# Patch embedding, per-token attention and gated feed-forward for 64 images with text

A Trainium2 kernel in raw Bass, and a series of changes to it. Each change is traced through the code, then its result is given.

Every engine runs `body` over the same slots of 82 steps. `AT` gives each piece of work a step counted from its image's start, so up to six images are in flight, and `images` yields the image `n` and its parity `p`. A `Signal` counts completions on one semaphore: image `n` owns `per` counts, and a primed signal starts from a base of two images' counts. TensorE writes its products and transposes into eight PSUM banks, and `turn` makes it wait until the bank's previous job has been read. DMAs issued from SP load the image patches and text, carry `qkv` and the attention output through DRAM, and store the result.

## The inputs

The reference program's inputs, by name, type and shape:

~~~text
x: float32 [64, 3, 224, 224]
txt: float32 [64, 77, 256]
L0_tok_ln1_g: float32 [768]
L0_tok_ln1_b: float32 [768]
L0_tok_W: float32 [768, 256]
L0_tok_b: float32 [256]
L0_tok_ln2_g: float32 [256]
L0_tok_ln2_b: float32 [256]
L0_attn_Wq: float32 [256, 256]
L0_attn_bq: float32 [256]
L0_attn_Wk: float32 [256, 256]
L0_attn_bk: float32 [256]
L0_attn_Wv: float32 [256, 256]
L0_attn_bv: float32 [256]
L0_attn_Wo: float32 [256, 256]
L0_attn_bo: float32 [256]
L0_ffn_W_r: float32 [256, 256]
L0_ffn_W_k: float32 [256, 256]
L0_ffn_W_v: float32 [256, 256]
L0_ffn_mu_r: float32 [256]
L0_ffn_mu_k: float32 [256]
~~~

## The kernel

This version passes the check below. Parts that the changes do not touch are left out, as marked.

~~~python
from contextlib import ExitStack
import concourse.bass as bass
from concourse import mybir
F32 = mybir.dt.float32
F32R = mybir.dt.float32r
ALU = mybir.AluOpType
ACT = mybir.ActivationFunctionType
AX = mybir.AxisListType
IMAGES, CH, SIDE = 64, 3, 224
PS = 16
GRID = SIDE // PS
PATCHES = GRID * GRID
HALF = PS // 2
XROWS = 2 * CH * GRID
KCH = 2 * CH
PDIM = KCH * 128
TXT = 77
T = PATCHES + TXT
TP = T + 1
E = 256
HEADS, HD = 16, 16
TT = 91
TILES = T // TT
LASTP = PATCHES - 2 * TT
GT = 8
GROUPS = 36
TG = GT * GROUPS
ROWS = GROUPS // 4
PARTS = [(0, 12), (12, 24), (24, 36)]
OUTS = 4 + 3
AVW = GT * (HD + 1)
QKV = 3 * HD
NQ = HEADS * QKV // 2
EPS = 1e-5
SLOT = 82
AT = dict(
    load=349, xcols=[365, 409, 424], stats=[367, 368, 369, 370, 398, 412, 420], sums=439, x=[408, 423, 428],
    xh=[410, 428, 438], xl=[425, 434, 442], tok=[443, 445], yt=[448, 450], stat=444, statc=444, rstd1=452,
    txt=461, y=[452, 453, 454], yn=[453, 455, 456], st2=[454, 457, 458], mv2=460, rstd2=462, hg=[462, 463, 468],
    h=[466, 470, 471], st3=[469, 472, 473], mv3=475, rstd3=478, xn=[482, 483, 485], xt=[486, 487], xnh=[488, 489],
    xnl=[489, 490], hb=535, qkv=[492, 497, 499, 502, 503, 504], qb=[497, 498, 500, 505, 508, 509], qkv_out=[502,
    506, 514], qkv_in=[515, 519, 520], spread=[531, 533, 534, 540, 548, 550, 551, 552], s=[564, 567, 570],
    mx=[567, 574, 581], sub=[570, 577, 583], exp=[572, 583, 586], pt=[580, 588, 591], ptc=[587, 594, 600],
    av=[595, 599, 600], rec=[599, 601, 605], osb=[600, 604, 607], o_out=610, o_in=614, ont=[621, 622], onh=[623,
    625], onl=[628, 629], wo=[631, 639, 640], h2=[638, 643, 646], st4=[645, 647, 648], mv4=650, rstd4=655, z=[657,
    658, 662], zt=[664, 665], ztc=[666, 667], d=[669, 673], mix=[670, 676, 677, 679], mixh=[675, 677, 678, 690],
    mixl=[682, 683, 684, 694], k=[685, 686], kr=[691, 692], ksq=[697, 703], kah=[702, 709], kal=[705, 715],
    r=[702, 706, 724], rt=[706, 713, 725], val=[716, 723, 726], rv=[724, 739, 742], add=[736, 739, 777], out=[746,
    750, 790])
BANK = dict(
    x=[3, 0, 1], tok=[1, 3], stat=[4], y=[7, 4, 7], xt=[6, 2], qkv=[7, 1, 2, 7, 2, 5], s=[3, 4, 0], pt=[6, 7, 4],
    av=[3, 6, 7], ont=[2, 1], wo=[5, 4, 2], zt=[4, 1], k=[5, 2], r=[4, 4, 7], val=[0, 1, 5])
XCUT = [(0, 5), (5, 10), (10, 14)]
def images(slot, slot_parity, step, offset):
    if (step - offset) % SLOT == 0:
        back = (step - offset) // SLOT
        n = slot + back
        if not isinstance(slot, int) or 0 <= n < IMAGES:
            yield n, (slot_parity + back) % 2
class Signal:
    def __init__(self, ctx, nc, name, per, primed=False, unit=1):
        self.sem = ctx.enter_context(nc.semaphore(name))
        self.per, self.unit = per * unit, unit
        self.base = 2 * self.per if primed else 0
    def wait(self, eng, n, count):
        eng.wait_ge(self.sem, n * self.per + (self.base + count * self.unit))
    def done(self, ins):
        ins.then_inc(self.sem, self.unit)
        return ins
def fusion_kernel(nc, x, txt, ln1_g, ln1_b, tok_w, tok_b, ln2_g, ln2_b, wq, bq, wk, bk, wv, bv, wo, bo,
                  w_r, w_k, w_v, mu_r, mu_k, out):
    with ExitStack() as ctx:
        def sb(name, shape, dt=F32):
            return ctx.enter_context(nc.sbuf_tensor(name, shape, dt))
        def sig(name, per, primed=False, unit=1):
            return Signal(ctx, nc, name, per, primed, unit)
        ident = sb("ident", [128, 128])
        ones = sb("ones", [128, 128])
        rowmask = sb("rowmask", [XROWS, GRID])
        tokmask = sb("tokmask", [128, GT])
        g2b, b2b, c0b, bob = (sb(n, [128, E]) for n in ("g2b", "b2b", "c0b", "bob"))
        bqkv = sb("bqkv", [128, HEADS, QKV])
        mus = sb("mus", [128, 2, 2])
        small = sb("small", [128, 16])
        epst, minus, powt = (small[:, k:k + TILES] for k in (0, 4, 8))
        wtok = sb("wtok", [128, 2, KCH, E], F32R)
        wqkv = sb("wqkv", [128, 2, 2, HEADS * QKV], F32R)
        wmat = {n: sb(n, [128, 2, 2, E], F32R) for n in ("woT", "wrT", "wkfT", "wvfT")}
        xim = sb("xim", [XROWS, HALF * SIDE])
        xcols = sb("xcols", [XROWS, GRID * 128])
        xst = sb("xst", [XROWS, GRID, 6])
        xs = sb("xs", [XROWS, 2, GRID])
        xtmp = sb("xtmp", [XROWS, 2, GRID])
        xspread = sb("xspread", [XROWS, 2, GRID, GRID])
        xT = sb("xT", [128, 2, KCH * GRID, GRID], F32R)
        stat1 = sb("stat1", [TT, TILES, 2])
        var1 = sb("var1", [TT, 2, TILES])
        rstd1 = sb("rstd1", [TT, TILES])
        yT = sb("yT", [128, 2, PATCHES])
        bn2, bn3, bn4 = (sb(n, [TT, TILES, 6]) for n in ("bn2", "bn3", "bn4"))
        mv2, mv3, mv4 = (sb(n, [TT, TILES, 2]) for n in ("mv2", "mv3", "mv4"))
        ve2, ve3, ve4 = (sb(n, [TT, TILES]) for n in ("ve2", "ve3", "ve4"))
# ... lines 103 to 129 left out
        def bank(name):
            return ctx.enter_context(nc.psum_tensor(name, [128, 512], F32))
        banks = [bank(f"bank{i}") for i in range(8)]
        qkv_dram = nc.dram_tensor("qkv_dram", (TG, HEADS, QKV), F32, kind="Internal").ap()
        o_dram = nc.dram_tensor("o_dram", (HEADS, T, HD), F32, kind="Internal").ap()
        raw_in = ctx.enter_context(nc.semaphore("raw_in"))
        prep_pe = ctx.enter_context(nc.semaphore("prep_pe"))
        prep_dve = ctx.enter_context(nc.semaphore("prep_dve"))
        prep_pool = ctx.enter_context(nc.semaphore("prep_pool"))
        ready = ctx.enter_context(nc.semaphore("ready"))
        settled = ctx.enter_context(nc.semaphore("settled"))
        def settle(eng):
            eng.sem_inc(settled, 1)
        x_in = sig("x_in", 2, unit=16)
        txt_in = sig("txt_in", 1, unit=16)
        x_stats = sig("x_stats", 1, True)
        sums_pool = sig("sums_pool", 8, True)
        x_cols = sig("x_cols", 3, True)
        x_tr = sig("x_tr", 3, True)
        x_hi = sig("x_hi", 3)
        x_lo = sig("x_lo", 3)
        stat_pe = sig("stat_pe", 1, True)
        stat_sb = sig("stat_sb", 2)
        rstd1_pool = sig("rstd1_pool", 5, True)
        tok_pe = sig("tok_pe", 2, True)
        yT_sb = sig("yT_sb", 2)
        y_pe = sig("y_pe", 3, True)
        y_sb = sig("y_sb", 3, True)
        st2 = sig("st2", 3)
        mv2_sb = sig("mv2_sb", 3)
# ... lines 160 to 170 left out
        qkv_sb = sig("qkv_sb", 6, True)
        qkv_out = [sig(f"qkv_out{c}", 1, True, unit=16) for c in range(TILES)]
        qkv_in = sig("qkv_in", 3, True, unit=16)
        hb_sb = sig("hb_sb", 1, True)
        kvb_sb = sig("kvb_sb", 8, True)
# ... lines 176 to 183 left out
        o_sb = sig("o_sb", 3, True)
        o_out = sig("o_out", OUTS, True, unit=16)
        on_in = sig("on_in", 1, True, unit=16)
        on_pe = sig("on_pe", 2, True)
# ... lines 188 to 213 left out
        READ = dict(x=x_lo, tok=yT_sb, stat=stat_sb, y=y_sb, xt=xn_lo, qkv=qkv_sb, s=s_sub, pt=pt_sb, av=o_sb,
                    ont=on_lo, wo=h2_sb, zt=zT_sb, k=kr_sb, r=r_tanh, val=rv_sb)
        def step_of(kind, j):
            return AT[kind][j] if isinstance(AT[kind], list) else AT[kind]
        JOBS = sorted(((kind, j) for kind in BANK for j in range(len(BANK[kind]))), key=lambda job: step_of(*job) % SLOT)
        def place(kind, j):
            return banks[BANK[kind][j]]
        block = ctx.enter_context(nc.Block())
        offsets = [o for at in AT.values() for o in (at if isinstance(at, list) else [at])]
        FIRST = max(offsets) // SLOT + 1
        LAST = IMAGES + min(offsets) // SLOT
        LAST -= (LAST - FIRST) % 2
        END = IMAGES + max(offsets) // SLOT
        def slots(eng, body):
            for slot in range(min(offsets) // SLOT, FIRST):
                body(slot, slot % 2)
            with eng.Fori(0, (LAST - FIRST) // 2) as i:
                for u in range(2):
                    body(i * 2 + (FIRST + u), (FIRST + u) % 2)
            for slot in range(LAST, END):
                body(slot, slot % 2)
# ... lines 235 to 239 left out
        WEIGHTS = [wq, wk, wv, wo, w_r, w_k, w_v]
        rawsq = flat[:, 3584:3584 + 7 * 2 * E].rearrange("p (n a e) -> p n a e", n=7, a=2)
        DVE_TOK = KCH + 1 + KCH + 1 + KCH + 2
        RAWS = 4 + 2 + 7 + 2 + 7 + 1
        @block.sync
        def _(sp):
            with nc.allow_non_contiguous_dma(reason="small vectors, once"):
                for c in range(2):
                    sp.dma_start(lnt[:, 3 * c:3 * c + 3], ln1_g[384 * c:384 * c + 384].rearrange("(p c) -> p c", c=CH)).then_inc(raw_in, 16)
                    sp.dma_start(lnt[:, 6 + 3 * c:9 + 3 * c], ln1_b[384 * c:384 * c + 384].rearrange("(p c) -> p c", c=CH)).then_inc(raw_in, 16)
                for s, v in ((0, mu_k), (1, mu_r)):
                    sp.dma_start(mus[:, s, :], v.rearrange("(k p) -> p k", p=128)).then_inc(raw_in, 16)
                for dst, v in ((g2b[:, :], ln2_g), (b2b[:, :], ln2_b), (c0b[:, :], tok_b), (bob[:, :], bo),
                               (bnat[:, 0, :], bq), (bnat[:, 1, :], bk), (bnat[:, 2, :], bv)):
                    sp.dma_start(dst, v.rearrange("(a e) -> a e", a=1).broadcast_to((128, E))).then_inc(raw_in, 16)
            for half in range(2):
                sp.dma_start(raw[:, 3 * half:3 * half + 3, :],
                             tok_w[384 * half:384 * half + 384, :].rearrange("(p c) e -> p c e", c=CH)).then_inc(raw_in, 16)
            for n, w in enumerate(WEIGHTS):
                sp.dma_start(rawsq[:, n, :, :], w.rearrange("(a p) e -> p a e", p=128)).then_inc(raw_in, 16)
            sp.wait_ge(prep_pool, 1)
            sp.dma_start(qkv_dram[T:TG, :, :].rearrange("t i j -> t (i j)"), qkvt[0:TG - T, 0, :]).then_inc(raw_in, 16)
            def after(signal, n, count):
                signal.wait(sp, n, count)
                settle(sp)
            def body(slot, par):
                for s in range(SLOT):
                    for n, p in images(slot, par, s, AT["load"]):
                        after(x_cols, n - 1, 3)
                        after(x_stats, n - 1, 1)
                        for half in range(2):
                            src = x[bass.ds(n, 1), :, :, :].rearrange("b c (i r) w -> (b c i) (r w)", r=PS)
                            x_in.done(sp.dma_start(xim[half * 42:half * 42 + 42, :],
                                                   src[:, half * HALF * SIDE:(half + 1) * HALF * SIDE]))
                    for n, p in images(slot, par, s, AT["txt"]):
                        after(hb_sb, n - 1, 1)
                        after(xn_sb, n - 1, 3)
                        txt_in.done(sp.dma_start(h[LASTP:TT, 2, :], txt[bass.ds(n, 1), :, :].rearrange("b t e -> (b t) e")))
                    for c in range(TILES):
                        for n, p in images(slot, par, s, AT["qkv_out"][c]):
                            after(qkv_sb, n, 2 * c + 2)
                            if c == 0:
                                after(qkv_in, n - 1, 3)
                            qkv_out[c].done(sp.dma_start(qkv_dram[TT * c:TT * c + TT, :, :].rearrange("t i j -> t (i j)"), qkvt[:, c, :]))
                    for c in range(TILES):
                        for n, p in images(slot, par, s, AT["qkv_in"][c]):
                            g0, g1 = TT * c // GT, TT * (c + 1) // GT if c < 2 else GROUPS
                            after(qkv_out[c], n, 1)
                            if c == 0:
                                after(kvb_sb, n - 1, 8)
                                after(s_pe, n - 1, 3)
                            qkv_in.done(sp.dma_start(qkv[:, g0:g1, :], qkv_dram[GT * g0:GT * g1, :, :].rearrange("(g t) i j -> (t i) g j", t=GT)))
                    for n, p in images(slot, par, s, AT["o_out"]):
                        after(o_sb, n, 3)
                        after(on_in, n - 1, 1)
                        full = T // (4 * GT)
                        dst = o_dram[:, 0:4 * GT * full, :].rearrange("q (b j t) d -> q j b (t d)", b=full, j=4)
                        for j in range(4):
                            o_out.done(sp.dma_start(dst[:, j, :, :], osb[32 * j:32 * j + HEADS, 0:full, :]))
                        for j in range(OUTS - 4):
                            t0 = GT * (4 * full + j)
                            t1 = min(t0 + GT, T)
                            o_out.done(sp.dma_start(o_dram[:, t0:t1, :].rearrange("q t d -> q (t d)"),
                                                    osb[32 * j:32 * j + HEADS, full, 0:HD * (t1 - t0)]))
                    for n, p in images(slot, par, s, AT["o_in"]):
                        after(o_out, n, OUTS)
                        after(on_pe, n - 1, 2)
                        rows = o_dram.rearrange("q t d -> (q t d)").rearrange("(c p e) -> p c e", c=TILES, e=E)
                        on_in.done(sp.dma_start(on[:, :, :], rows))
                    for c in range(TILES):
                        for n, p in images(slot, par, s, AT["out"][c]):
                            after(out_sb, n, c + 1)
                            if c == 0:
                                after(out_dma, n - 1, 3)
                            o = out[bass.ds(n, 1), :, :].rearrange("b t e -> (b t) e")
                            out_dma.done(sp.dma_start(o[TT * c:TT * c + TT, :], h2[:, p, c, :]))
            slots(sp, body)
            out_dma.wait(sp, IMAGES - 1, 3)
            qkv_in.wait(sp, IMAGES - 1, 3)
            on_in.wait(sp, IMAGES - 1, 1)
        @block.gpsimd
        def _(pool):
            def prep(ins):
                ins.then_inc(prep_pool, 1)
# ... lines 324 to 352 left out
            def rsqrt(n, mv, ve, rs, done, nm=None):
                done.done(nc.gpsimd.tensor_tensor(ve[:, :], mv[:, :, 1], epst[0:TT, :], ALU.add))
                done.wait(pool, n, 1)
                done.done(nc.gpsimd.tensor_tensor(rs[:, :], ve[:, :], powt[0:TT, :], ALU.pow))
                if nm is not None:
                    done.done(nc.gpsimd.tensor_tensor(nm[:, :], mv[:, :, 0], minus[0:TT, :], ALU.mult))
                    done.wait(pool, n, 3)
                    done.done(nc.gpsimd.tensor_tensor(nm[:, :], nm[:, :], rs[:, :], ALU.mult))
            def body(slot, par):
                for s in range(SLOT):
                    for n, p in images(slot, par, s, AT["sums"]):
                        me, mo, ve, vo = (xst[:, :, k] for k in (1, 4, 2, 5))
                        x_stats.wait(pool, n, 1)
                        stat_pe.wait(pool, n - 1, 1)
                        sums_pool.done(nc.gpsimd.tensor_tensor(xs[:, 0, :], me, mo, ALU.add))
# ... lines 368 to 440 left out
        def _(dve):
            V = nc.vector
            count = [0]
            def prep(ins):
                ins.then_inc(prep_dve, 1)
                count[0] += 1
                return count[0]
# ... lines 448 to 488 left out
            def aggregate(n, c, bn, st, mv, mv_sb, rows=TT):
                st.wait(dve, n, c + 1)
                settle(dve)
                mv_sb.done(V.bn_aggr(mv[0:rows, c, :], bn[0:rows, c, :]))
            def body(slot, par):
                for s in range(SLOT):
# ... lines 495 to 508 left out
                            av_pe.wait(dve, n, part + 1)
                            rsum_sb.done(V.reciprocal(rsum[:, GT * r0:GT * r1].unsqueeze(2), val[:, :, HD:HD + 1]))
                        for n, p in images(slot, par, s, AT["osb"][part]):
                            av_pe.wait(dve, n, part + 1)
                            rsum_sb.wait(dve, n, part + 1)
                            o_out.wait(dve, n - 1, OUTS)
                            o_sb.done(V.tensor_tensor(osb[:, r0:r1, :].rearrange("p b (t d) -> p (b t) d", d=HD),
                                                      val[:, :, 0:HD],
                                                      rsum[:, GT * r0:GT * r1].unsqueeze(2).broadcast_to((128, GT * (r1 - r0), HD)), ALU.mult))
                    for k in range(7):
                        for n, p in images(slot, par, s, AT["stats"][k]):
                            if k == 0:
                                x_in.wait(dve, n, 2)
                                sums_pool.wait(dve, n - 1, 4)
                            for w in (2 * k, 2 * k + 1):
                                last = V.bn_stats(xst[:, w, :], xim[:, :].rearrange("p (r w) -> p r w", w=SIDE)[:, :, PS * w:PS * w + PS])
                            if k == 6:
                                x_stats.done(last)
                    for job, (w0, w1) in enumerate(XCUT):
                        for n, p in images(slot, par, s, AT["xl"][job]):
                            x_hi.wait(dve, n, job + 1)
                            src = place("x", job)[:, 0:XROWS * (w1 - w0)].rearrange("p (w j) -> p j w", j=XROWS)
                            x_lo.done(V.tensor_tensor(xT[:, 1, :, w0:w1], src, xT[:, 0, :, w0:w1].bitcast(F32), ALU.subtract))
                    for n, p in images(slot, par, s, AT["statc"]):
                        stat_pe.wait(dve, n, 1)
                        rstd1_pool.wait(dve, n - 1, 5)
                        src = place("stat", 0)
                        stat_sb.done(V.tensor_copy(stat1[:, 0:2, :], src[0:TT, 0:4].rearrange("p (c s) -> p c s", s=2)))
                        stat_sb.done(V.tensor_copy(stat1[0:LASTP, 2, :], src[0:LASTP, 4:6]))
                    for c in range(TILES):
                        rows = TT if c < 2 else LASTP
# ... lines 540 to 545 left out
                        for n, p in images(slot, par, s, AT["st2"][c]):
                            y_sb.wait(dve, n, c + 1)
                            st2.done(V.bn_stats(bn2[0:rows, c, :], yxn[0:rows, c, :]))
                        for n, p in images(slot, par, s, AT["mv2"]):
                            rs2_pool.wait(dve, n - 1, 2)
# ... lines 551 to 576 left out
                    for job in range(6):
                        for n, p in images(slot, par, s, AT["qb"][job]):
                            c, half = job // 2, job % 2
                            qkv_pe.wait(dve, n, job + 1)
                            if half == 0:
                                qkv_out[c].wait(dve, n - 1, 1)
# ... lines 583 to 617 left out
        def _(act):
            A = nc.scalar
            act.wait_ge(ready, 1)
            def body(slot, par):
                for s in range(SLOT):
                    for t in range(GT):
                        for n, p in images(slot, par, s, AT["spread"][t]):
                            if t == 0:
                                qkv_in.wait(act, n, 3)
                                av_pe.wait(act, n - 1, 3)
                            kvb_sb.done(A.activation(kvb[:, :, t, 0:2 * HD], qkv[:, :, HD:QKV], ACT.Copy, scale=tokmask[:, t:t + 1]))
                    for part, (g0, g1) in enumerate(PARTS):
                        r0, r1 = g0 // 4, g1 // 4
                        for n, p in images(slot, par, s, AT["exp"][part]):
                            s_sub.wait(act, n, part + 1)
                            p_exp.done(A.activation(probs[:, r0:r1, :, :], probs[:, r0:r1, :, :], ACT.Exp))
                        for n, p in images(slot, par, s, AT["ptc"][part]):
                            pt_pe.wait(act, n, part + 1)
                            av_pe.wait(act, n - 1, part + 1)
                            pt_sb.done(A.activation(probsT[:, r0:r1, :], place("pt", part)[:, 0:128 * (r1 - r0)], ACT.Copy))
                    for job, (w0, w1) in enumerate(XCUT):
                        for n, p in images(slot, par, s, AT["xcols"][job]):
                            if job == 0:
                                x_in.wait(act, n, 2)
                                x_tr.wait(act, n - 1, 3)
                            x_cols.done(A.activation(
                                xcols[:, 128 * w0:128 * w1].rearrange("p (w r q) -> p w r q", r=HALF, q=PS),
                                xim[:, :].rearrange("p (r w q) -> p w r q", r=HALF, q=PS)[:, w0:w1, :, :], ACT.Copy))
                        for n, p in images(slot, par, s, AT["xh"][job]):
                            x_tr.wait(act, n, job + 1)
                            if job == 0:
                                tok_pe.wait(act, n - 1, 2)
                            src = place("x", job)[:, 0:XROWS * (w1 - w0)].rearrange("p (w j) -> p j w", j=XROWS)
                            x_hi.done(A.activation(xT[:, 0, :, w0:w1], src, ACT.Copy))
                    for m in range(2):
                        for n, p in images(slot, par, s, AT["yt"][m]):
                            tok_pe.wait(act, n, m + 1)
                            y_pe.wait(act, n - 1, 3)
                            yT_sb.done(A.activation(yT[:, m, :], place("tok", m)[:, 0:PATCHES], ACT.Copy))
                    for c in range(TILES):
                        for n, p in images(slot, par, s, AT["xn"][c]):
# ... lines 659 to 664 left out
                    for k in range(2):
                        for n, p in images(slot, par, s, AT["xnh"][k]):
                            xn_pe.wait(act, n, k + 1)
                            qkv_pe.wait(act, n - 1, 6)
                            xn_hi.done(A.activation(xnT[:, 0, k, 0:T], place("xt", k)[:, 0:T], ACT.Copy))
                    for k in range(2):
                        for n, p in images(slot, par, s, AT["onh"][k]):
                            on_pe.wait(act, n, k + 1)
                            wo_pe.wait(act, n - 1, 3)
                            on_hi.done(A.activation(onT[:, 0, k, 0:T], place("ont", k)[:, 0:T], ACT.Copy))
                    for c in range(TILES):
                        for n, p in images(slot, par, s, AT["z"][c]):
# ... lines 677 to 706 left out
        def _(pe):
            mm, tr = nc.tensor.matmul, nc.tensor.transpose
            def product(psum, left, right):
                terms = [(a, b, k) for k in range(2) for a, b in ((0, 0), (0, 1), (1, 0))]
                for t, (a, b, k) in enumerate(terms):
                    last = mm(psum, left(a, k), right(b, k), start=t == 0, stop=t == len(terms) - 1)
                return last
            def turn(slot, kind, j):
                same = [job for job in JOBS if BANK[job[0]][job[1]] == BANK[kind][j]]
                at = same.index((kind, j)) - 1
                while True:
                    if at < 0:
                        at, slot = at + len(same), slot - 1
                    kind, j = same[at]
                    n = slot - step_of(kind, j) // SLOT
                    if not isinstance(slot, int) or 0 <= n < IMAGES:
                        return READ[kind].wait(pe, n, 2 if kind == "stat" else j + 1)
                    if slot < 0:
                        return
                    at -= 1
            pe.wait_ge(raw_in, RAWS * 16)
            pe.wait_ge(prep_pool, 6)
            pe.wait_ge(prep_dve, KCH)
            for ch in range(KCH):
                last = mm(banks[0][:, 0:E], c0rep[:, ch, :], raw[:, ch, :], start=ch == 0, stop=ch == KCH - 1)
            last.then_inc(prep_pe, 1)
            pe.wait_ge(prep_dve, 2 * KCH + 1)
            for ch in range(KCH):
                last = mm(banks[2][:, 0:E], ones[:, :], raw[:, ch, :], start=ch == 0, stop=ch == KCH - 1)
            last.then_inc(prep_pe, 1)
            for n in range(len(WEIGHTS)):
                if n >= 2:
                    pe.wait_ge(prep_dve, DVE_TOK + 4 * (n - 1))
                for k in range(2):
                    for a in range(2):
                        last = tr(banks[n % 2][:, E * k + 128 * a:E * k + 128 * a + 128], rawsq[:, n, a, 128 * k:128 * k + 128], ident[:, :])
                last.then_inc(prep_pe, 1)
            pe.wait_ge(ready, 1)
            def body(slot, par):
                for s in range(SLOT):
                    for part, (g0, g1) in enumerate(PARTS):
                        for n, p in images(slot, par, s, AT["s"][part]):
                            if part == 0:
                                kvb_sb.wait(pe, n, 8)
                            turn(slot, "s", part)
                            for g in range(g0, g1):
                                row, j = (g - g0) // 4, g % 4
                                last = mm(place("s", part)[32 * j:32 * j + 32, 128 * row:128 * row + 128], qkv[:, g, 0:2 * HD],
                                          kvb[:, g, :, 0:HD], start=True, stop=True)
                            s_pe.done(last)
                        for n, p in images(slot, par, s, AT["pt"][part]):
                            p_exp.wait(pe, n, part + 1)
                            turn(slot, "pt", part)
                            for row in range((g1 - g0) // 4):
                                last = tr(place("pt", part)[:, 128 * row:128 * row + 128],
                                          probs[:, g0 // 4 + row, :, :].rearrange("p t k -> p (t k)"), ident[:, :])
                            pt_pe.done(last)
                        for n, p in images(slot, par, s, AT["av"][part]):
                            pt_sb.wait(pe, n, part + 1)
                            turn(slot, "av", part)
                            for g in range(g0, g1):
                                row, j = (g - g0) // 4, g % 4
                                last = mm(place("av", part)[32 * j:32 * j + 32, AVW * row:AVW * row + AVW], probsT[:, g // 4, 32 * j:32 * j + 32],
                                          kvb[:, g, :, HD:2 * HD + 1], start=True, stop=True)
                            av_pe.done(last)
                    for job, (w0, w1) in enumerate(XCUT):
                        for n, p in images(slot, par, s, AT["x"][job]):
                            x_cols.wait(pe, n, job + 1)
                            turn(slot, "x", job)
                            for w in range(w0, w1):
                                last = tr(place("x", job)[:, XROWS * (w - w0):XROWS * (w - w0) + XROWS],
                                          xcols[:, 128 * w:128 * w + 128], ident[0:XROWS, 0:XROWS])
                            x_tr.done(last)
                    for m in range(2):
                        for n, p in images(slot, par, s, AT["tok"][m]):
                            x_lo.wait(pe, n, 3)
                            turn(slot, "tok", m)
                            terms = [(a, b, ch) for ch in range(KCH) for a, b in ((0, 0), (0, 1), (1, 0))]
                            for t, (a, b, ch) in enumerate(terms):
                                last = mm(place("tok", m)[:, 0:PATCHES], wtok[:, a, ch, 128 * m:128 * m + 128],
                                          xT[:, b, GRID * ch:GRID * ch + GRID, :], start=t == 0, stop=t == len(terms) - 1)
                            tok_pe.done(last)
                    for n, p in images(slot, par, s, AT["stat"]):
                        turn(slot, "stat", 0)
                        sums_pool.wait(pe, n, 8)
                        for c in range(TILES):
                            rows = TT if c < 2 else LASTP
                            for v in range(2):
                                last = mm(place("stat", 0)[0:rows, 2 * c + v:2 * c + v + 1],
                                          xspread[:, v, :, :].rearrange("p i w -> p (i w)")[:, TT * c:TT * c + rows],
                                          ones[0:XROWS, 0:1], start=True, stop=True)
                        stat_pe.done(last)
                    for c in range(TILES):
                        rows = TT if c < 2 else LASTP
                        for n, p in images(slot, par, s, AT["y"][c]):
                            yT_sb.wait(pe, n, 2)
                            turn(slot, "y", c)
                            for m in range(2):
                                last = tr(place("y", c)[0:rows, 128 * m:128 * m + 128], yT[:, m, TT * c:TT * c + rows], ident[:, :])
                            y_pe.done(last)
                    for k in range(2):
                        for n, p in images(slot, par, s, AT["xt"][k]):
                            xn_sb.wait(pe, n, 3)
                            turn(slot, "xt", k)
                            for c in range(TILES):
                                last = tr(place("xt", k)[:, TT * c:TT * c + TT], yxn[:, c, 128 * k:128 * k + 128], ident[0:TT, 0:TT])
                            xn_pe.done(last)
                    for job in range(6):
                        for n, p in images(slot, par, s, AT["qkv"][job]):
                            c, half = job // 2, job % 2
                            xn_lo.wait(pe, n, 2)
                            turn(slot, "qkv", job)
                            qkv_pe.done(product(place("qkv", job)[0:TT, 0:NQ], lambda a, k: xnT[:, a, k, TT * c:TT * c + TT],
                                                lambda b, k: wqkv[:, b, k, NQ * half:NQ * half + NQ]))
                    for k in range(2):
                        for n, p in images(slot, par, s, AT["ont"][k]):
                            on_in.wait(pe, n, 1)
                            turn(slot, "ont", k)
                            for c in range(TILES):
                                last = tr(place("ont", k)[:, TT * c:TT * c + TT], on[:, c, 128 * k:128 * k + 128], ident[0:TT, 0:TT])
                            on_pe.done(last)
                    for c in range(TILES):
                        for n, p in images(slot, par, s, AT["wo"][c]):
                            on_lo.wait(pe, n, 2)
                            turn(slot, "wo", c)
                            wo_pe.done(product(place("wo", c)[0:TT, 0:E], lambda a, k: onT[:, a, k, TT * c:TT * c + TT],
                                               lambda b, k: wmat["woT"][:, b, k, :]))
                    for k in range(2):
                        for n, p in images(slot, par, s, AT["zt"][k]):
                            z_sb.wait(pe, n, 3)
                            turn(slot, "zt", k)
                            for c in range(TILES):
                                last = tr(place("zt", k)[:, TT * c:TT * c + TT], z[:, c, 128 * k:128 * k + 128], ident[0:TT, 0:TT])
                            z_pe.done(last)
                    for m in range(2):
                        for n, p in images(slot, par, s, AT["k"][m]):
                            mix_lo.wait(pe, n, 2)
                            turn(slot, "k", m)
                            k_pe.done(product(place("k", m)[:, 0:TP], lambda a, k: wmat["wkfT"][:, a, k, 128 * m:128 * m + 128],
                                              lambda b, k: mixp[:, 0, b, k, :]))
                    for c in range(TILES):
                        for n, p in images(slot, par, s, AT["r"][c]):
                            mix_lo.wait(pe, n, 4)
                            turn(slot, "r", c)
                            r_pe.done(product(place("r", c)[0:TT, 0:E], lambda a, k: mixp[:, 1, a, k, TT * c:TT * c + TT],
                                              lambda b, k: wmat["wrT"][:, b, k, :]))
                        for n, p in images(slot, par, s, AT["val"][c]):
                            ka_lo.wait(pe, n, 2)
                            turn(slot, "val", c)
                            val_pe.done(product(place("val", c)[0:TT, 0:E], lambda a, k: kaT[:, a, k, TT * c:TT * c + TT],
                                                lambda b, k: wmat["wvfT"][:, b, k, :]))
            slots(pe, body)
INPUTS = ["x", "txt", "L0_tok_ln1_g", "L0_tok_ln1_b", "L0_tok_W", "L0_tok_b", "L0_tok_ln2_g", "L0_tok_ln2_b",
          "L0_attn_Wq", "L0_attn_bq", "L0_attn_Wk", "L0_attn_bk", "L0_attn_Wv", "L0_attn_bv", "L0_attn_Wo",
          "L0_attn_bo", "L0_ffn_W_r", "L0_ffn_W_k", "L0_ffn_W_v", "L0_ffn_mu_r", "L0_ffn_mu_k"]
def kernel(**inputs):
# ... lines 863 to 867 left out
    for name in INPUTS:
        a = np.ascontiguousarray(inputs[name])
        arrays[f"in_{name}"] = a
        args.append(nc.dram_tensor(f"in_{name}", a.shape, mybir.dt.from_np(a.dtype), kind="ExternalInput").ap())
    args.append(nc.dram_tensor("out", (IMAGES, T, E), F32, kind="ExternalOutput").ap())
# ... lines 873 to 875 left out
~~~

## The check

Each version is built for the chip and then run in the instruction-level simulator with its race detector on. The run must end, and the outputs must be finite and agree with the reference within bounds. A version can fail by a data race (a PSUM bank conflict among them), a semaphore race, a deadlock, NaN or inf, wrong values, a read of memory that it has not written, or a refusal by the build. The simulator fills memory that was never written with NaN and refuses most reads of bytes that still belong to an earlier tile.

## Change 1, to the kernel above

~~~diff
--- before.py
+++ after.py
@@ -34,7 +34,7 @@
 EPS = 1e-5
 SLOT = 82
 AT = dict(
-    load=349, xcols=[365, 409, 424], stats=[367, 368, 369, 370, 398, 412, 420], sums=439, x=[408, 423, 428],
+    load=349, stats=[367, 368, 369, 370, 398, 412, 420], sums=439, x=[408, 423, 428],
     xh=[410, 428, 438], xl=[425, 434, 442], tok=[443, 445], yt=[448, 450], stat=444, statc=444, rstd1=452,
     txt=461, y=[452, 453, 454], yn=[453, 455, 456], st2=[454, 457, 458], mv2=460, rstd2=462, hg=[462, 463, 468],
     h=[466, 470, 471], st3=[469, 472, 473], mv3=475, rstd3=478, xn=[482, 483, 485], xt=[486, 487], xnh=[488, 489],
@@ -86,8 +86,7 @@
         wtok = sb("wtok", [128, 2, KCH, E], F32R)
         wqkv = sb("wqkv", [128, 2, 2, HEADS * QKV], F32R)
         wmat = {n: sb(n, [128, 2, 2, E], F32R) for n in ("woT", "wrT", "wkfT", "wvfT")}
-        xim = sb("xim", [XROWS, HALF * SIDE])
-        xcols = sb("xcols", [XROWS, GRID * 128])
+        xcols = sb("xcols", [XROWS, 2, GRID, 128])
         xst = sb("xst", [XROWS, GRID, 6])
         xs = sb("xs", [XROWS, 2, GRID])
         xtmp = sb("xtmp", [XROWS, 2, GRID])
@@ -140,11 +139,10 @@
         settled = ctx.enter_context(nc.semaphore("settled"))
         def settle(eng):
             eng.sem_inc(settled, 1)
-        x_in = sig("x_in", 2, unit=16)
+        x_in = sig("x_in", 2 * HALF, True, unit=16)
         txt_in = sig("txt_in", 1, unit=16)
         x_stats = sig("x_stats", 1, True)
         sums_pool = sig("sums_pool", 8, True)
-        x_cols = sig("x_cols", 3, True)
         x_tr = sig("x_tr", 3, True)
         x_hi = sig("x_hi", 3)
         x_lo = sig("x_lo", 3)
@@ -265,12 +263,14 @@
             def body(slot, par):
                 for s in range(SLOT):
                     for n, p in images(slot, par, s, AT["load"]):
-                        after(x_cols, n - 1, 3)
-                        after(x_stats, n - 1, 1)
+                        after(x_in, n - 1, 2 * HALF)
+                        after(x_tr, n - 2, 3)
+                        after(x_stats, n - 2, 1)
                         for half in range(2):
-                            src = x[bass.ds(n, 1), :, :, :].rearrange("b c (i r) w -> (b c i) (r w)", r=PS)
-                            x_in.done(sp.dma_start(xim[half * 42:half * 42 + 42, :],
-                                                   src[:, half * HALF * SIDE:(half + 1) * HALF * SIDE]))
+                            src = x[bass.ds(n, 1), :, :, :].rearrange("b c (i r) (w q) -> (b c i) w r q", r=PS, q=PS)
+                            for r in range(HALF):
+                                x_in.done(sp.dma_start(xcols[half * 42:half * 42 + 42, p, :, PS * r:PS * r + PS],
+                                                       src[:, :, half * HALF + r, :]))
                     for n, p in images(slot, par, s, AT["txt"]):
                         after(hb_sb, n - 1, 1)
                         after(xn_sb, n - 1, 3)
@@ -518,10 +518,10 @@
                     for k in range(7):
                         for n, p in images(slot, par, s, AT["stats"][k]):
                             if k == 0:
-                                x_in.wait(dve, n, 2)
+                                x_in.wait(dve, n, 2 * HALF)
                                 sums_pool.wait(dve, n - 1, 4)
                             for w in (2 * k, 2 * k + 1):
-                                last = V.bn_stats(xst[:, w, :], xim[:, :].rearrange("p (r w) -> p r w", w=SIDE)[:, :, PS * w:PS * w + PS])
+                                last = V.bn_stats(xst[:, w, :], xcols[:, p, w, :])
                             if k == 6:
                                 x_stats.done(last)
                     for job, (w0, w1) in enumerate(XCUT):
@@ -636,13 +636,6 @@
                             av_pe.wait(act, n - 1, part + 1)
                             pt_sb.done(A.activation(probsT[:, r0:r1, :], place("pt", part)[:, 0:128 * (r1 - r0)], ACT.Copy))
                     for job, (w0, w1) in enumerate(XCUT):
-                        for n, p in images(slot, par, s, AT["xcols"][job]):
-                            if job == 0:
-                                x_in.wait(act, n, 2)
-                                x_tr.wait(act, n - 1, 3)
-                            x_cols.done(A.activation(
-                                xcols[:, 128 * w0:128 * w1].rearrange("p (w r q) -> p w r q", r=HALF, q=PS),
-                                xim[:, :].rearrange("p (r w q) -> p w r q", r=HALF, q=PS)[:, w0:w1, :, :], ACT.Copy))
                         for n, p in images(slot, par, s, AT["xh"][job]):
                             x_tr.wait(act, n, job + 1)
                             if job == 0:
@@ -771,11 +764,11 @@
                             av_pe.done(last)
                     for job, (w0, w1) in enumerate(XCUT):
                         for n, p in images(slot, par, s, AT["x"][job]):
-                            x_cols.wait(pe, n, job + 1)
+                            x_in.wait(pe, n, 2 * HALF)
                             turn(slot, "x", job)
                             for w in range(w0, w1):
                                 last = tr(place("x", job)[:, XROWS * (w - w0):XROWS * (w - w0) + XROWS],
-                                          xcols[:, 128 * w:128 * w + 128], ident[0:XROWS, 0:XROWS])
+                                          xcols[:, p, w, :], ident[0:XROWS, 0:XROWS])
                             x_tr.done(last)
                     for m in range(2):
                         for n, p in images(slot, par, s, AT["tok"][m]):
~~~

The change drops `xim` and ScalarE's copy into `xcols`, and loads each image by sixteen DMAs straight into one of two `xcols` halves that `bn_stats` and the transposes read. Two things are to be checked: whether the `x_tr` and `x_stats` waits on `n - 2` cover every reader of the half being overwritten, and whether the `x_in` waits prove that all sixteen DMAs of image `n` have landed.

Image `n` owns `xcols[:, p]`, whose previous owner is image `n - 2`. The readers there are fourteen `bn_stats`, the last carrying `x_stats.done(last)`, and fourteen transposes in three jobs, each raising `x_tr` on its last. The Trainium skill's page "PSUM — Partial Sum Buffer" states that VectorE's queue is strict FIFO and that matmuls complete in program order.

The load of `n` waits for `x_tr` at 6 + 3(n − 2) + 3 = 3n + 3 and `x_stats` at n + 1, the totals with image `n - 2` finished. Images 0 and 1 ask for at most 6 and 2, which are the primed bases. Every reader of the half is covered.

For `x_in`, `per` is 16 × 16 = 256 and `base` is 512. The load first waits for 512 + 256n, so every DMA through image `n - 1` has landed before image `n` is issued. VectorE and TensorE wait for 768 + 256n. Image `n + 1` is not issued below that value, so only image `n`'s sixteen full increments reach it.

Verdict: it passes the check.

Result: the version passed the check.

## Change 2, on top of change 1

~~~diff
--- before.py
+++ after.py
@@ -139,7 +139,7 @@
         settled = ctx.enter_context(nc.semaphore("settled"))
         def settle(eng):
             eng.sem_inc(settled, 1)
-        x_in = sig("x_in", 2 * HALF, True, unit=16)
+        x_in = sig("x_in", 2 * HALF, unit=16)
         txt_in = sig("txt_in", 1, unit=16)
         x_stats = sig("x_stats", 1, True)
         sums_pool = sig("sums_pool", 8, True)
@@ -263,7 +263,6 @@
             def body(slot, par):
                 for s in range(SLOT):
                     for n, p in images(slot, par, s, AT["load"]):
-                        after(x_in, n - 1, 2 * HALF)
                         after(x_tr, n - 2, 3)
                         after(x_stats, n - 2, 1)
                         for half in range(2):
~~~

The change declares `x_in` without priming and removes the load's wait on `x_in` for image `n - 1`. Two things are to be checked: whether an `x_in` wait for image `n` can be met only by image `n`'s own DMAs having landed, and whether the remaining `x_tr` and `x_stats` waits order each load after every earlier access to its half of `xcols`.

Unprimed, `base` is 0 and sixteen DMAs add 256, so `x_in.wait(dve, n, 2 * HALF)` asks for 256 at image 0. SP's waits before the loads of images 0 and 1 ask for `x_tr` at 3 and 6 and `x_stats` at 1 and 2. The primed bases 6 and 2 meet all four. The two loads stand at steps 349 and 431, and SP's next entry is `txt=461`, so 32 DMAs can be in flight on one semaphore.

The Trainium skill's page "DMA: Bandwidth & Descriptors" says that each participating engine posts its own +1, and that a later DMA's early completions can fill an earlier one's count. Image 1's increments can therefore lift `x_in` to 256 while rows of image 0 are missing. VectorE's wait at step 367 passes, and `bn_stats` reads bytes that have not landed.

The `n - 2` waits do cover the reads of a half. Its earlier writes are ordered only through these same `x_in` waits, and the first such load, image 2 at step 513, comes later. The semaphore race is met at VectorE's `x_in` wait.

Verdict: it fails with a semaphore race.

Result: the version failed with a semaphore race.

~~~text
SemaphoreRace: DVE (I-2016) waits for semaphore $106 x_in >= 256, which can be met by SP (I-80) (incremented it to 16), SP (I-81) (incremented it to 32), SP (I-82) (incremented it to 48), SP (I-83) (incremented it to 64), SP (I-84) (incremented it to 80), SP (I-85) (incremented it to 96), SP (I-86) (incremented it to 112), SP (I-87) (incremented it to 128), SP (I-88) (incremented it to 144), SP (I-89) (incremented it to 160), SP (I-90) (incremented it to 176), SP (I-91) (incremented it to 192), SP (I-92) (incremented it to 208), SP (I-93) (incremented it to 224), SP (I-94) (incremented it to 240), SP (I-95) (incremented it to 256) and also by SP (I-100) (incremented it to 272), SP (I-101) (incremented it to 288), SP (I-102) (incremented it to 304), SP (I-103) (incremented it to 320), SP (I-104) (incremented it to 336), SP (I-105) (incremented it to 352), SP (I-106) (incremented it to 368), SP (I-107) (incremented it to 384), SP (I-108) (incremented it to 400), SP (I-109) (incremented it to 416), SP (I-110) (incremented it to 432), SP (I-111) (incremented it to 448), SP (I-112) (incremented it to 464), SP (I-113) (incremented it to 480), SP (I-114) (incremented it to 496), SP (I-115) (incremented it to 512): on hardware the wait may pass after either.
~~~

## Change 3, on top of change 1

~~~diff
--- before.py
+++ after.py
@@ -139,7 +139,7 @@
         settled = ctx.enter_context(nc.semaphore("settled"))
         def settle(eng):
             eng.sem_inc(settled, 1)
-        x_in = sig("x_in", 2 * HALF, True, unit=16)
+        x_in = sig("x_in", 2 * HALF, unit=16)
         txt_in = sig("txt_in", 1, unit=16)
         x_stats = sig("x_stats", 1, True)
         sums_pool = sig("sums_pool", 8, True)
~~~

The change declares `x_in` without priming, so its waits count from zero, and keeps the load's wait on image `n - 1`. Two things are to be checked: whether `after(x_in, n - 1, 2 * HALF)` at image 0 asks for a value that `x_in` already holds, and whether the VectorE and TensorE waits on `x_in` match the total that the DMAs reach.

`wait` asks for `n * self.per + (self.base + count * self.unit)`. With `base` 0 and `per` 256, `after(x_in, n - 1, 2 * HALF)` at image 0 asks for −256 + 256 = 0, which an untouched semaphore holds. The same load asks for `x_tr` at 3 and `x_stats` at 1, below their primed bases 6 and 2, so SP issues image 0. At image `n` the request is 256n, exactly what n earlier images of sixteen DMAs at 16 each add.

VectorE and TensorE both ask for 256n + 256, the total once image `n`'s DMAs have all posted; for image 63 that is 16384, so neither waits for a count that never comes. SP issues image `n + 1` only after itself seeing 256(n + 1). No later DMA can stand in for a missing one, and the value proves that all sixteen have landed.

Reuse of a half is held by `x_tr` at 3n + 3 and `x_stats` at n + 1, the totals after image `n - 2`'s third transpose job and last `bn_stats`. Each load follows both readers.

Verdict: it passes the check.

Result: the version passed the check.
